# A change to a kernel

A Trainium2 kernel in raw Bass. Each change is traced through the code before it is run; then its result is given, and at the end why.

## The inputs

From the reference program:

~~~python
kernel_name = 'mk_conv_attn_hybrid_d4_conv_nchw256_r4_712b72'
~~~

The reference program's inputs, by name, type and shape:

~~~text
x: float32 [32, 64, 16, 16]
L0_conv_W: float32 [64, 4]
L0_conv_b: float32 [64]
L1_conv_Wq: float32 [64, 64]
L1_conv_bq: float32 [64]
L1_conv_Wkv: float32 [128, 64]
L1_conv_bkv: float32 [128]
L1_conv_Wproj: float32 [64, 64]
L1_conv_bproj: float32 [64]
L1_conv_dwc_w: float32 [8, 1, 5, 5]
L1_conv_dwc_b: float32 [8]
L1_conv_scale_param: float32 [1, 1, 64]
L2_attn_fc_w: float32 [64, 64]
L2_attn_fc_b: float32 [64]
L2_attn_score_w: float32 [64]
L2_ffn_gate_w: float32 [64, 16]
L2_ffn_gate_b: float32 [16]
L2_ffn_w1: float32 [16, 64, 128]
L2_ffn_w2: float32 [16, 64, 128]
L2_ffn_w3: float32 [16, 128, 64]
L3_attn_qkv_w: float32 [64, 1024]
L3_attn_qkv_b: float32 [1024]
L3_attn_lunchbox: float32 [64, 32]
L3_attn_proj_w: float32 [512, 64]
L3_attn_proj_b: float32 [64]
L3_ffn_gate_w: float32 [64, 16]
L3_ffn_gate_b: float32 [16]
L3_ffn_w1: float32 [16, 64, 128]
L3_ffn_w2: float32 [16, 64, 128]
L3_ffn_w3: float32 [16, 128, 64]
~~~

## The kernel

This version passes the check below. Parts that the changes do not touch are left out, as marked.

~~~python
from contextlib import ExitStack
import numpy as np
import concourse.bass as bass
from concourse import mybir
F32 = mybir.dt.float32
F32R = mybir.dt.float32r
ALU = mybir.AluOpType
ACT = mybir.ActivationFunctionType
AX = mybir.AxisListType
B, C, HH, WW = 32, 64, 16, 16
N = HH * WW
P = 128
Q = B // 2
NT = Q * 2 * 2
NH, HD = 8, C // 8
KS = 5
E, HID = 16, 128
H3 = 8
G = 4
QG = Q // G
# ... lines 21 to 24 left out
    def then(ins):
        n[0] += 1
        ins.then_inc(sem, 1)
        eng.wait_ge(sem, n[0])
# ... lines 29 to 38 left out
        def sb(name, shape, dt=F32):
            return st.enter_context(nc.sbuf_tensor(name, shape, dt))
        ps = st.enter_context(nc.psum_tensor("n_ps", [P, 8, BANK], F32))
# ... lines 42 to 60 left out
        small, big_w, x_in = sem("n_small"), sem("n_bigw"), [sem(f"n_x{g}") for g in range(G)]
        pe_ready, mv_ready, gm_ready, var_ready, sd_ready = (
            sem("n_pe"), sem("n_mv"), sem("n_gm"), sem("n_var"), sem("n_sd"))
        scale_in, bias_in, exp_in, exp_out, ln_in, ln_out = (sem("n_" + n) for n in ("sc", "bi", "ei", "eo", "li", "lo"))
        wt_ready, rowk_ps, later, norm_ready = sem("n_wt"), sem("n_rkp"), sem("n_later"), sem("n_nr")
        own_v, own_p, zeroed = sem("n_ownv"), sem("n_ownp"), sem("n_zero")
        sely_in, turned, rowk_sb, band_ps = (sem("n_" + n) for n in ("sy", "tu", "rks", "bp"))
# ... lines 68 to 226 left out
def stage_qkv(nc, sem, A, K, xn, wqkv, brow, rows2, rowk, sely, mask, bp, epsv, T, QKf, V, FM, S):
    with ExitStack() as st:
        def sb(name, shape, dt=F32):
            return st.enter_context(nc.sbuf_tensor(name, shape, dt))
        ps = st.enter_context(nc.psum_tensor("q_ps", [P, 8, BANK], F32))
# ... lines 232 to 244 left out
        def rows(ap):
            return ap.rearrange("p (r c) -> p r c", c=C)
        def of_depth(t, par, d):
            return t[:, :, par, 0:2 * C].rearrange("p q (b c) -> p q b c", c=C)[:, :, :, d * NH:(d + 1) * NH]
        with nc.Block() as block:
# ... lines 250 to 362 left out
            def _(pool):
# ... lines 364 to 370 left out
            def _(dve):
                then = counter(dve, own_v)
                for g in range(G + 3):
# ... lines 374 to 388 left out
                    if 0 <= g - 2 < G:
# ... lines 390 to 392 left out
                        dve.tensor_tensor(n2[:, r], n2[:, r], n6[:, r], ALU.mult).then_inc(f_ready, 1)
                        scale(dve, g - 2, 0)
def stage_attend(nc, sem, A, K, Xc, QKf, V, FM, wproj, mask, bp, X, WR, XD, zeros, zeroed, weights_in):
    with ExitStack() as st:
        def sb(name, shape, dt=F32):
            return st.enter_context(nc.sbuf_tensor(name, shape, dt))
        ps = st.enter_context(nc.psum_tensor("a_ps", [P, 8, BANK], F32))
# ... lines 400 to 408 left out
        nd_mm, y_ready, yf_ready, t_mm, o_ready, pr_mm, pr_ev = (
            sem("a_" + n) for n in ("nm", "yr", "yf", "tm", "or", "pm", "pe"))
        zeros_set = sem("a_zs")
        with nc.Block() as block:
            @block.sync
            def _(sp):
# ... lines 415 to 421 stand in the diff
                def kv(q):
                    if q >= 2:
                        pe.wait_ge(kv_ev, q - 1)
# ... lines 425 to 448 left out
                def turn(q):
                    if q == 0:
                        pe.wait_ge(qt_ev, Q // 2)
                    if q >= 2:
                        pe.wait_ge(o_ready, q - 1)
                    pe.wait_ge(yf_ready, q + 1)
                    for par in range(2):
                        ins = pe.transpose(ps[:, 2 + q % 2, par * P:(par + 1) * P], yf[:, q % 2, par], K["ident"][:])
                    ins.then_inc(t_mm, 1)
# ... lines 458 to 475 left out
            def _(act):
# ... lines 477 to 486 left out
            def _(pool):
# ... lines 488 to 494 left out
            def _(dve):
# ... lines 496 to 524 left out
    def __init__(self, nc, sem, st, tag, X, out, done, room=None, sq=None):
        self.X, self.out, self.done = X, out, done
        self.xm = st.enter_context(nc.sbuf_tensor(tag + "xm", [P, Q, 2, 2 * C], F32))[:] if room is None else room
        self.sq = st.enter_context(nc.sbuf_tensor(tag + "sq", [P, 2, QG * 4 * C], F32))[:] if sq is None else sq
# ... lines 529 to 536 left out
    def rows(self, t, g):
        return self.flat(t, g).rearrange("p (r c) -> p r c", c=C)
# ... lines 539 to 585 left out
    def part_vector(self, dve, then, part, more=lambda g: None):
        groups = (2 * part, 2 * part + 1)
        for step in (self.sum, lambda dve, then, g: self.center(dve, g), self.variance, self.normalize):
            for g in groups:
                step(dve, then, g)
        for g in groups:
            more(g)
# ... lines 593 to 608 left out
        ln, k = ln_of(), NT // G
        return [(ln.rows(ln.xm if xn is None else xn, g), ln.rows(ln.xm, g), ln.r[:, g * k:(g + 1) * k].unsqueeze(2).to_broadcast([P, k, C]))]
    return out
def stage_pool(nc, sem, A, K, X, LW):
    with ExitStack() as st:
        def sb(name, shape, dt=F32):
            return st.enter_context(nc.sbuf_tensor(name, shape, dt))
        ps = st.enter_context(nc.psum_tensor("p_ps", [P, 8, BANK], F32))
        H = sb("p_h", [P, Q, 2, 2 * C])
# ... lines 618 to 633 left out
        normed, ht_mm, ht_ev, w_mm, w_ev, fc_mm, tanh_done, e_mm = (
            sem("p_" + n) for n in ("normed", "htm", "hte", "wm", "we", "fc", "tanh", "em"))
        exp_in, exp_out, a_ready, spread, scanned = (sem("p_" + n) for n in ("xi", "xo", "ar", "sp", "sc"))
        weighed = [sem(f"p_wg{par}") for par in range(2)]
        ln = LayerNorm(nc, sem, st, "p_", X, plain_norm_out(lambda: ln, H), normed)
        def by_batch(t, par):
            return t[:, :, par, :].rearrange("p q (b c) -> p c q b", b=2)
        with nc.Block() as block:
# ... lines 642 to 645 left out
            def add(eng, par):
                eng.wait_ge(scanned, par + 1)
                rows = X[:, :, par, :].rearrange("p q (b c) -> p q b c", b=2)
                eng.tensor_tensor(rows, rows, BH[:, par].rearrange("p (c q b) -> p q b c", q=Q, b=2), ALU.add)
            @block.sync
            def _(sp):
# ... lines 652 to 661 left out
            def _(pool):
# ... lines 663 to 669 left out
            def _(pe):
# ... lines 671 to 692 left out
            def _(act):
# ... lines 694 to 708 left out
            def _(dve):
# ... lines 710 to 713 left out
                for b2 in range(2):
                    rows = slice(b2 * C, b2 * C + C)
# ... lines 716 to 724 left out
                dve.tensor_tensor(dd[:, :, 0, :], m[:, :, 0:B], m[:, :, 1:B + 1], ALU.subtract).then_inc(exp_in, 1)
                dve.tensor_tensor(dd[:, :, 1, :], e[:], m[:, :, 1:B + 1], ALU.subtract).then_inc(exp_in, 1)
                dve.wait_ge(exp_out, 1)
# ... lines 728 to 734 left out
                dve.tensor_tensor(co[:, :, 0, :], co[:, :, 0, :], s[:, :, 0:B], ALU.mult).then_inc(a_ready, 1)
                weigh(dve, 0)
                dve.wait_ge(weighed[0], 1)
                for par in range(2):
                    dve.wait_ge(spread, par + 1)
                    dve.wait_ge(weighed[par], 1)
                    dve.tensor_tensor_scan(BH[:, par], AE[:, par], BH[:, par], 0.0, ALU.mult, ALU.add
                                           ).then_inc(scanned, 1)
                add(dve, 1)
BS = 256
# ... lines 745 to 784 stand in the diff
        self.blk = sb("blk", [P, 4, E])
        self.own = sb("own", [P, NBLK, E])
        self.ownf = sb("ownf", [P, NBLK])
        self.slotf = sb("slotf", [P, TH])
    def blocks_room(self, st, sem, outlives):
        def sb(name, shape, dt=F32):
            return st.enter_context(self.nc.sbuf_tensor(self.L + name, shape, dt))
        def sems(*names):
# ... lines 793 to 861 stand in the diff
                                        bass.IndirectOffsetOnAxis(self.slot[:, part, k, t:t + 1], 0)
# ... lines 863 to 1033 stand in the diff
            then(dve.scalar_tensor_tensor(out=key[:], in0=key[:], scalar=-64.0, in1=iota,
                                          op0=ALU.mult, op1=ALU.add))
            then(dve.tensor_reduce(m[:, 5], key[:], AX.X, ALU.min))
            if k == 1:
                dve.tensor_tensor(m[:, 2], m[:, 1], m[:, 0], ALU.subtract).then_inc(self.exp_in, 1)
# ... lines 1039 to 1042 left out
        dve.tensor_tensor(by_tile(self.tot[:]), one1[:], key[:], ALU.add).then_inc(self.counted, 1)
        dve.wait_ge(self.exp_out, part + 1)
# ... lines 1045 to 1062 left out
        for k, one in ((0, one1), (1, key)):
            then(dve.tensor_tensor(lg[:], one[:], by_tile(self.off[:]), ALU.mult))
            then(dve.tensor_reduce(self.slotf[:], lg[:], AX.X, ALU.add))
            dve.tensor_copy(self.slot[:, part, k], self.slotf[:]).then_inc(self.slotted, 1)
            dve.wait_ge(self.slotted, 2 * part + k + 1)
        wide_b = [P, NBLK, E]
        then(dve.tensor_tensor(self.own[:], blk[:, 1].unsqueeze(1).to_broadcast(wide_b),
# ... lines 1070 to 1121 stand in the diff
    def combine_quarter(self, dve, then, part, j):
        TQ = TH // 4
        dve.wait_ge(self.gathered[part * 4 + j], 16 * 2 * TQ)
        t0 = part * TH + j * TQ
        x = self.X[:].rearrange("p q a (b c) -> p (q a b) c", b=2)[:, t0:t0 + TQ]
        for k in range(2):
            y = self.GY[part][:, k, j * TQ:(j + 1) * TQ]
            share = self.mx[:, part, 4 + k, j * TQ:(j + 1) * TQ].unsqueeze(2).to_broadcast([P, TQ, C])
            then(dve.tensor_tensor(y, y, share, ALU.mult))
            then(dve.tensor_tensor(x, x, y, ALU.add))
def stage_mixture(nc, sem, mix, first, ready, weights_in, outlives=None):
# ... lines 1133 to 1147 stand in the diff
                pool.wait_ge(*ready)
                for part in range(first, PARTS):
                    mix.scatter(pool, part)
                for part in range(PARTS - 1):
                    mix.gather(pool, part)
            @block.tensor
# ... lines 1154 to 1170 stand in the diff
                        mix.combine(dve, then, part)
def load_linear(sp, A, LW, loaded):
    weights = A["L3_attn_qkv_w"].rearrange("c (s a h d) -> s a c h d", s=2, a=2, d=C)
    bias = A["L3_attn_qkv_b"].rearrange("(s a h d) -> s a d h", s=2, a=2, d=C)
    for k in range(2):
        rows = slice(k * C, (k + 1) * C)
        for s in range(2):
            for a in range(2):
                sp.dma_start(LW["wraw"][rows, s, :, a, :], weights[s, a]).then_inc(loaded, 16)
        sp.dma_start(LW["bq"][rows], bias[0, k], allow_slow_non_contiguous=True).then_inc(loaded, 16)
        sp.dma_start(LW["bv"][rows], bias[1, k], allow_slow_non_contiguous=True).then_inc(loaded, 16)
        sp.dma_start(LW["lb"][rows], A["L3_attn_lunchbox"]).then_inc(loaded, 16)
        sp.dma_start(LW["praw"][rows], A["L3_attn_proj_w"].rearrange("(j d) o -> d j o", d=C)).then_inc(loaded, 16)
        sp.dma_start(LW["pbias"][rows], A["L3_attn_proj_b"].rearrange("(o a) -> o a", a=1)).then_inc(loaded, 16)
    sp.wait_ge(loaded, 16 * 18)
def stage_linear(nc, sem, A, K, X, WR, weights_in, LW, mix, mix_next):
    SCALE = 1.0 / 8.0
    BC = 4
    NC3 = B // BC
    KP = NC3 // PARTS
    BP = B // PARTS
    HP = H3 // 2
    with ExitStack() as st:
        def sb(name, shape, dt=F32):
            return st.enter_context(nc.sbuf_tensor("l_" + name, shape, dt))
        ps = st.enter_context(nc.psum_tensor("l_ps", [P, 8, BANK], F32))
        xn = sb("xn", [P, B // PARTS, 2, C])
        xT = sb("xT", [P, B // PARTS, P])
        sx = sb("sx", [P, B])
        pwb = sb("pwb", [P, H3, 2, C])
        twin = sb("twin", [P, C])
        wraw, praw, pbias, bq, bv, lb = (LW[n] for n in ("wraw", "praw", "pbias", "bq", "bv", "lb"))
# ... lines 1203 to 1209 stand in the diff
        v_mm, v_ev, o_mm, o_ev, t_mm, t_ev = (sem("l_" + n) for n in ("vm", "ve", "om", "oe", "tm", "te"))
        def out(g):
            k = NT // G
            pairs = []
            for par in range(2):
# ... lines 1215 to 1217 left out
                pairs.append((dst, src, r.unsqueeze(3).to_broadcast([P, QG, 2, C])))
            return pairs
        ln = LayerNorm(nc, sem, st, "l_", X, out, normed,
                       room=xT[:].rearrange("p b n -> p (b n)").rearrange("p (q a c) -> p q a c", a=2, c=2 * C))
# ... lines 1222 to 1232 stand in the diff
                mix_next.load_gate(sp)
                load_weights(sp, A, "L3_ffn", WR, weights_in)
            @block.gpsimd
            def _(pool):
# ... lines 1237 to 1239 left out
            def _(pe):
                def channel_major(k):
                    pe.wait_ge(normed, k // 2 + 1)
# ... lines 1243 to 1255 left out
                def value(k, h):
# ... lines 1257 to 1261 left out
                    for par in range(2):
                        rows = slice(par * C, (par + 1) * C)
# ... lines 1264 to 1277 left out
                def turn(k, step):
                    b, par = step // 2, step % 2
                    if step == 0:
                        pe.wait_ge(o_ev, 4 * (k + 1))
                        if k >= 2:
                            pe.wait_ge(t_ev, 2 * (k - 1))
                    ins = pe.matmul(ps[:, 6 + k % 2, step * C:(step + 1) * C],
                                    oT[:, k % 2, b, par].rearrange("p a h m -> p (a h m)"), twin[:], start=True, stop=True)
                    if step == 7:
                        ins.then_inc(t_mm, 1)
                def tokens(part):
# ... lines 1289 to 1295 stand in the diff
                    sums(part)
                    for k in range(part * KP - 1, (part + 1) * KP + 1):
                        for step in range(H3):
# ... lines 1299 to 1304 left out
                    if part == 0:
                        pe.wait_ge(v_ev, KP * HP * 2)
                        pe.wait_ge(o_ev, 4 * KP)
                        pe.wait_ge(t_ev, 2 * KP)
# ... lines 1309 to 1311 left out
            def _(act):
                def out_rows(k):
# ... lines 1314 to 1318 left out
                    for a in range(2):
                        rows = slice(a * C, (a + 1) * C)
# ... lines 1321 to 1324 left out
                def tokens(part):
                    ln.part_scalar(act, part)
                    for k in range(part * KP, (part + 1) * KP):
                        act.wait_ge(xt_mm, k + 1)
                        for u in range(2):
                            ins = act.copy(xT[:, 4 * (k % KP) + 2 * u:4 * (k % KP) + 2 * u + 2].rearrange("p b (j m) -> p b j m", j=4),
                                           ps[:, k % 2, 2 * u * P:2 * (u + 1) * P].rearrange("p (b m j) -> p b j m", b=2, j=4))
                        ins.then_inc(xt_ev, 1)
# ... lines 1333 to 1340 left out
            def _(dve):
                then = counter(dve, own_v)
                def prepare():
                    dve.memset(oT[:], 0.0).then_inc(w_ready, 1)
                    then(dve.memset(pwb[:], 0.0))
                    for k in range(2):
                        rows = slice(k * C, (k + 1) * C)
                        dve.tensor_copy(pwb[rows, :, k, :], praw[rows]).then_inc(w_ready, 1)
                    dve.tensor_tensor(twin[:], K["ident"][:, 0:C], K["ident"][:, C:P], ALU.add).then_inc(w_ready, 1)
# ... lines 1350 to 1352 left out
                def gains(part):
                    b = slice(part * BP, (part + 1) * BP)
                    dve.wait_ge(xt_ev, (part + 1) * KP)
                    dve.tensor_reduce(sx[:, b], xT[:], AX.X, ALU.add).then_inc(sx_ready, 1)
# ... lines 1357 to 1360 left out
                def value(k, h):
# ... lines 1362 to 1364 left out
                    for par in range(2):
                        dve.wait_ge(v_mm, 2 * n + par + 1)
                        dve.scalar_tensor_tensor(
# ... lines 1368 to 1370 left out
                            op0=ALU.add, op1=ALU.mult).then_inc(v_ev, 1)
# ... lines 1372 to 1377 left out
                def last_rows():
                    mix.combine(dve, then, PARTS - 1)
                for part in range(PARTS):
                    if part == 0:
# ... lines 1382 to 1388 stand in the diff
                    for k in range(part * KP, (part + 1) * KP):
                        for h in range(HP):
                            value(k, h)
# ... lines 1392 to 1395 left out
def stage_out(nc, sem, K, X, out, mix):
    with ExitStack() as st:
        ps = st.enter_context(nc.psum_tensor("o_ps", [P, 4, BANK], F32))
        Y = st.enter_context(nc.sbuf_tensor("o_y", [P, Q, N], F32))
        mm, ev, stored, added = (sem("o_" + n) for n in ("mm", "ev", "st", "ad"))
        out_v = out.rearrange("(q b) c y w -> (b c) q (y w)", b=2)
        with nc.Block() as block:
            @block.gpsimd
            def _(pool):
                mix.gather(pool, PARTS - 1)
            @block.tensor
            def _(pe):
# ... lines 1408 to 1419 left out
            def _(act):
# ... lines 1421 to 1423 left out
            def _(dve):
# ... lines 1425 to 1428 left out
            def _(sp):
                for k in range(Q // 2):
                    sp.wait_ge(ev, k + 1)
                    sp.dma_start(out_v[:, 2 * k:2 * k + 2, :], Y[:, 2 * k:2 * k + 2, :]).then_inc(stored, 16)
                sp.wait_ge(stored, 16 * (Q // 2))
def build(nc, A, out):
    with ExitStack() as ctx:
        def sb(name, shape, dt=F32):
            return ctx.enter_context(nc.sbuf_tensor(name, shape, dt))
# ... lines 1438 to 1443 left out
            nc.all_engine_barrier()
            used[:] = keep
        X = sb("X", [P, Q, 2, 2 * C])
# ... lines 1447 to 1453 stand in the diff
            def tmp(name, shape, dt=F32):
                return st.enter_context(nc.sbuf_tensor(name, shape, dt))
            Xc = tmp("Xc", [P, Q, N])
# ... lines 1457 to 1461 left out
            with ExitStack() as st2:
                xn = st2.enter_context(nc.sbuf_tensor("xn0", [P, Q, N], F32))
# ... lines 1464 to 1470 left out
                stage_norm(nc, sem, A, K, Xc, xn, wqkv, brow, rows2, wproj, rowk, sely, epsv, T)
                stage_qkv(nc, sem, A, K, xn, wqkv, brow, rows2, rowk, sely, mask, bp, epsv, T, QKf, V, FM,
                          S=X[:].rearrange("p (g q) a c -> p g (q a c)", g=2))
            WR = ctx.enter_context(nc.sbuf_tensor("WR", [P, E, WC], F32, side="right"))
            zeros = ctx.enter_context(nc.sbuf_tensor("zeros", [P, 4 * P], F32, side="right"))
            stage_attend(nc, sem, A, K, Xc, QKf, V, FM, wproj, mask, bp, X, WR, XD, zeros, zeroed, weights_in)
# ... lines 1477 to 1523 left out
def kernel(**inputs):
# ... lines 1525 to 1528 left out
    for name, a in [(n, inputs[n]) for n in _INS] + list(shape_constants().items()):
        a = np.ascontiguousarray(a)
        arrays[f"in_{name}"] = a
        A[name] = nc.dram_tensor(f"in_{name}", a.shape, mybir.dt.from_np(a.dtype), kind="ExternalInput").ap()
# ... lines 1533 to 1536 left out
~~~

## The check

Each version is built for the chip and then run in the instruction-level simulator with its race detector on. The run must end, and the outputs must be finite and agree with the reference within bounds. A version can fail by a data race, a semaphore race, a deadlock, NaN or inf, wrong values, a read of memory that it has not written, or a refusal by the build. The simulator fills memory that was never written with NaN and refuses most reads of bytes that still belong to an earlier tile.

## Change 1, to the kernel above

~~~diff
--- before.py
+++ after.py
@@ -415,7 +415,7 @@
                 load_weights(sp, A, "L2_ffn", WR, weights_in)
                 sp.wait_ge(zeros_set, 1)
                 for part in range(PARTS):
-                    rows = XD[part].rearrange("(p a b) c -> p a (b c)", p=P, b=4)
+                    rows = XD[part].rearrange("(p a b) c -> p a (b c)", p=P, b=8)
                     sp.dma_start(rows, zeros[:].unsqueeze(1).to_broadcast(rows.shape)).then_inc(zeroed, 16)
             @block.tensor
             def _(pe):
@@ -745,40 +745,44 @@
 PARTS = 2
 TH = NT // PARTS
 UNIT = 2
+SB = 4
+BSB = BS // SB
 NU = -(-(2 * TH * P // BS + E - 1) // UNIT)
 NBLK = NU * UNIT
 WC = 2 * HID + C
+I32 = mybir.dt.int32
 class Mixture:
     def __init__(self, nc, sem, kept, A, K, X, L, WR, XD, YD, GY_last):
         def sb(name, shape, dt=F32):
             return kept.enter_context(nc.sbuf_tensor(L + name, shape, dt))
         self.nc, self.A, self.K, self.X, self.L, self.WR, self.XD, self.YD = nc, A, K, X, L, WR, XD, YD
         self.mx = sb("mx", [P, PARTS, 6, TH])
-        self.slot = sb("slot", [P, PARTS, 2, TH], mybir.dt.int32)
-        self.owner = sb("owner", [P, PARTS, NU, UNIT], mybir.dt.int32)
-        self.gw, self.gb, self.gwr = sb("gw", [P, E]), sb("gb", [P, E]), sb("gwr", [P, 2, E], F32R)
-        self.HL = [None] * PARTS
+        self.slot = sb("slot", [P, PARTS, 2, TH], I32)
+        self.owner = sb("owner", [P, PARTS, NBLK], I32)
+        self.gw, self.gb = sb("gw", [P, E]), sb("gb", [P, E])
+        self.XN = [None] * PARTS
         self.GY = [None] * (PARTS - 1) + [GY_last]
         def sems(*names):
             return [sem(L + n) for n in names]
-        self.g_loaded, self.gw_split, self.normed = sems("gl", "gs", "nm")
-        self.hi, self.lo, self.tr_mm, self.tr_ev, self.lg_mm, self.exp_in, self.exp_out = sems(
-            "hi", "lo", "tm", "te", "lm", "xi", "xo")
+        self.g_loaded, self.normed = sems("gl", "nm")
+        self.tr_mm, self.tr_ev, self.lg_mm, self.lg_out, self.exp_in, self.exp_out = sems("tm", "te", "lm", "lv", "xi", "xo")
         self.counted, self.ranked, self.owned, self.slotted = sems("cn", "rk", "ow", "sl")
         self.scattered = sems(*(f"sc{h}" for h in range(PARTS)))
         self.gathered = sems(*(f"ga{j}" for j in range(PARTS * 4)))
         self.ln = LayerNorm(nc, sem, kept, L, X, plain_norm_out(lambda: self.ln, None), self.normed, room=0, sq=0)
-    def routing_room(self, st, tag, parts, ps, xm=None, sq=None, **lent):
+    def tiles_room(self, st, tag, parts):
+        self.ln.xm = st.enter_context(self.nc.sbuf_tensor(self.L + tag + "xm", [P, len(parts) * Q // PARTS, 2, 2 * C], F32))[:]
+        for part in parts:
+            tiles = self.ln.xm.rearrange("p q a (b c) -> p (q a b) c", b=2)
+            self.XN[part] = tiles[:, part % len(parts) * TH:(part % len(parts) + 1) * TH]
+    def routing_room(self, st, tag, ps, sq=None, **lent):
         def sb(name, shape, dt=F32):
             if name in lent:
                 return lent[name]
             return st.enter_context(self.nc.sbuf_tensor(self.L + tag + name, shape, dt))
         self.ps = ps
-        self.ln.xm = sb("xm", [P, Q // PARTS, 2, 2 * C])[:] if xm is None else xm
         self.ln.sq = sb("sq", [P, 2, QG * 4 * C])[:] if sq is None else sq
-        for part in parts:
-            self.HL[part] = sb(f"hl{part}", [P, TH, 2, C])
-        self.XS = sb("xs", [P, 4, 4 * P], F32R)
+        self.XT = sb("xt", [P, 4, 4 * P])
         self.lg, self.key, self.one1 = sb("lg", [P, TH, E]), sb("key", [P, TH, E]), sb("one1", [P, TH, E])
         self.tot, self.cum, self.off = sb("tot", [P, E, TH], F32R), sb("cum", [P, E, TH]), sb("off", [P, E, TH])
         self.nbk = sb("nbk", [P, E, TH * P // BS])
@@ -793,69 +797,56 @@
             return [sem(self.L + n) for n in names]
         self.GY = [(outlives or st).enter_context(self.nc.sbuf_tensor(f"{self.L}gy{h}", [P, 2, TH, C], F32))
                    for h in range(PARTS - 1)] + self.GY[-1:]
-        self.xb = sb("xb", [P, 4, 4, P])
-        self.xt = sb("xt", [P, 2, UNIT * BS], F32R)
-        self.wb = sb("wb", [P, 4, UNIT, WC])
-        self.wr = sb("wr", [P, 4, 2, UNIT, WC], F32R)
-        self.gate = sb("gate", [P, 2, UNIT * BS])
-        self.hid = sb("hid", [P, 2, UNIT * BS])
-        self.hh = sb("hh", [P, 2, UNIT * BS], F32R)
-        self.hlo = sb("hlo", [P, 2, UNIT * BS], F32R)
-        self.yb = sb("yb", [P, 4, 4 * C])
+        self.xb = sb("xb", [P, 4, SB * C])
+        self.xc = sb("xc", [P, 2, 2, P])
+        self.wr = sb("wr", [P, 3, UNIT, 2 * HID])
+        self.gate = sb("gate", [P, 2, 2, BS])
+        self.hid = sb("hid", [P, 2, UNIT, 2, P])
+        self.yb = sb("yb", [P, 4, SB * C])
         self.own_v, = sems("ov")
-        self.x_in, self.w_in, self.stored = (sems(*(f"{n}{j}" for j in range(4))) for n in ("xl", "wl", "ys"))
-        self.turned, self.xt_out, self.up1, self.up2, self.down = sems("bt", "bx", "b1", "b2", "bd")
-        self.w_hi, self.w_lo, self.silu, self.prod, self.h_hi, self.h_lo, self.y_out = sems(
-            "wh", "wo", "si", "pr", "hh_", "ho", "yo")
-    def free(self, eng, sem, part, n, depth):
-        if isinstance(n, int) and n < depth:
-            if part:
-                eng.wait_ge(sem, part * NU)
-        else:
-            eng.wait_ge(sem, part * NU + n - depth + 1)
-    def steps(self, eng, body):
-        for n in range(8):
-            body(n, n % 4, n // 4)
-        last = (NU - 3) // 4
-        with eng.Fori(2, last) as i:
-            for j in range(4):
-                body(i * 4 + j, j, i)
-        for n in range(4 * last, NU):
-            body(n, n % 4, n // 4)
-    def filled(self, part, j, i):
-        return 16 * (part * ((NU + 3 - j % 4) // 4) + i + j // 4 + 1)
-    def unit_rows(self, t, n):
-        rows = t.rearrange("(n b p s) c -> n p b (s c)", b=UNIT, p=P, s=BS // P)
-        return rows[bass.ds(n, 1)].rearrange("n p b c -> p (n b) c")
+        self.x_in, self.stored = (sems(*(f"{n}{j}" for j in range(4))) for n in ("xl", "ys"))
+        self.w_act, self.w_dve = sems("wa", "wv")
+        self.turned, self.xc_out, self.up, self.silu, self.prod, self.down, self.y_out = sems(
+            "bt", "bx", "bu", "si", "pr", "bd", "yo")
     def load_gate(self, sp):
         for k in range(2):
             sp.dma_start(self.gw[k * C:(k + 1) * C, :], self.A[self.L + "_gate_w"]).then_inc(self.g_loaded, 16)
         sp.dma_start(self.gb[:], self.A[self.L + "_gate_b"].rearrange("(a c) -> a c", a=1).to_broadcast([P, E])
                      ).then_inc(self.g_loaded, 16)
     def sync(self, sp):
+        def load(n):
+            part = n // NU
+            if n % NU == 0:
+                sp.wait_ge(self.scattered[part], 16 * 2 * TH)
+            if n >= 4:
+                sp.wait_ge(self.turned, n - 3)
+            rows = self.XD[part].rearrange("(n p s) c -> n p (s c)", p=P, s=SB)
+            sp.dma_start(self.xb[:, n % 4], rows[n % NU]).then_inc(self.x_in[n % 4], 16)
+        def store(n):
+            sp.wait_ge(self.y_out, n + 1)
+            rows = self.YD[n // NU].rearrange("(n b p s h) c -> n s p b (h c)", b=UNIT, p=BSB, s=2, h=2)
+            for s in range(2):
+                sp.dma_start(rows[n % NU, s], self.yb[s * BSB:(s + 1) * BSB, n % 4].rearrange("p (b x) -> p b x", b=UNIT)
+                             ).then_inc(self.stored[n % 4], 16)
         for part in range(PARTS):
-            def fetch(n, j, i):
-                self.free(sp, self.w_lo, part, n, 4)
-                owners = self.owner[0:1, part, bass.ds(n, 1)].rearrange("p n b -> p (n b)")
-                _, experts = self.nc.values_load_multi_w_load_instructions(
-                    owners, engines=[mybir.EngineType.SP], min_val=0, max_val=E - 1)
-                for b in range(UNIT):
-                    sp.dma_start(self.wb[:, j, b:b + 1], self.WR[:, bass.ds(experts[b], 1)]).then_inc(self.w_in[j], 16)
-            sp.wait_ge(self.owned, part + 1)
-            self.steps(sp, fetch)
+            for n in range(NU + 4):
+                if n < NU:
+                    load(part * NU + n)
+                if n >= 4:
+                    store(part * NU + n - 4)
         for j in range(4):
-            sp.wait_ge(self.stored[j], 16 * PARTS * ((NU + 3 - j) // 4))
+            sp.wait_ge(self.stored[j], 32 * ((PARTS * NU + 3 - j) // 4))
     def scatter(self, pool, part):
         for k in range(2):
             pool.wait_ge(self.slotted, 2 * part + k + 1)
             for t in range(TH):
                 pool.indirect_dma_start(self.XD[part], bass.IndirectOffsetOnAxis(self.slot[:, part, k, t:t + 1], 0),
-                                        self.HL[part][:, t].rearrange("p a c -> p (a c)"), None
+                                        self.XN[part][:, t], None
                                         ).then_inc(self.scattered[part], 16)
     def gather(self, pool, part):
         if part < PARTS - 1:
             for j in range(4):
-                pool.wait_ge(self.stored[j], 16 * (part + 1) * ((NU + 3 - j) // 4))
+                pool.wait_ge(self.stored[j], 32 * (((part + 1) * NU + 3 - j) // 4))
         for t in range(TH):
             for k in range(2):
                 pool.indirect_dma_start(self.GY[part][:, k, t], None, self.YD[part],
@@ -863,171 +854,136 @@
                                         ).then_inc(self.gathered[part * 4 + t // (TH // 4)], 16)
     def route_tensor(self, pe, part, between=lambda: None):
         ps, K = self.ps, self.K
-        TG, KG = NT // G, NT // G // 4
-        for g in (2 * part, 2 * part + 1):
-            pe.wait_ge(self.lo, g + 1)
-            for k in range(g * KG, (g + 1) * KG):
-                if k >= 2:
-                    pe.wait_ge(self.tr_ev, k - 1)
-                for u in range(4):
-                    ins = pe.transpose(ps[:, k % 2, u * P:(u + 1) * P],
-                                       self.HL[part][:, (4 * k + u) % TH].rearrange("p a c -> p (a c)"), K["ident"][:])
-                ins.then_inc(self.tr_mm, 1)
-            pe.wait_ge(self.gw_split, 2)
-            for t in range(g * TG, (g + 1) * TG):
-                pe.wait_ge(self.tr_ev, t // 4 + 1)
-                ins = pe.matmul(ps[:, 2 + t // TG, t % TG * 2 * E:(t % TG + 1) * 2 * E],
-                                self.XS[:, t // 4 % 4, t % 4 * P:(t % 4 + 1) * P],
-                                self.gwr[:].rearrange("p a e -> p (a e)"), start=True, stop=True)
-                if t % 4 == 3:
-                    ins.then_inc(self.lg_mm, 1)
+        for k in range(4 * part, 4 * part + 4):
+            pe.wait_ge(self.normed, k // 2 + 1)
+            if k >= 2:
+                pe.wait_ge(self.tr_ev, k - 1)
+            for u in range(4):
+                i = 8 * (k % 4) + 2 * u
+                ins = pe.transpose(ps[:, k % 2, u * P:(u + 1) * P],
+                                   self.XN[part][:, i:i + 2].rearrange("p t c -> p (t c)"), K["ident"][:])
+            ins.then_inc(self.tr_mm, 1)
+        pe.wait_ge(self.g_loaded, 48)
+        if part:
+            pe.wait_ge(self.lg_out, part)
+        for i in range(TH):
+            pe.wait_ge(self.tr_ev, 4 * part + i // 8 + 1)
+            half = slice(i % 2 * C, (i % 2 + 1) * C)
+            ins = pe.matmul(ps[:, 2 + i % 2, i // 2 * E:(i // 2 + 1) * E],
+                            self.XT[half, i // 8, i // 2 % 4 * P:(i // 2 % 4 + 1) * P], self.gw[half], start=True, stop=True)
+        ins.then_inc(self.lg_mm, 1)
         between()
         pe.wait_ge(self.counted, part + 1)
         m = self.tot[:].rearrange("p e t -> p (e t)")
         pe.matmul(ps[:, 6, :], K["upper"][:], m, start=True, stop=True)
         pe.matmul(ps[:, 7, :], K["ones"][:], m, start=True, stop=True).then_inc(self.ranked, 1)
         pe.wait_ge(self.slotted, 2 * part + 2)
+    def experts(self, eng, engine, n, b0, b1):
+        if n % NU == 0:
+            eng.wait_ge(self.owned, n // NU + 1)
+        owners = self.owner[0:1, n // NU, n % NU * UNIT + b0:n % NU * UNIT + b1]
+        _, found = self.nc.values_load_multi_w_load_instructions(owners, engines=[engine], min_val=0, max_val=E - 1)
+        return found
+    def stage(self, eng, engine, copy, n, b0, b1, done):
+        found = self.experts(eng, engine, n, b0, b1)
+        if n >= 3:
+            eng.wait_ge(self.up, n - 2)
+        for b in range(b0, b1):
+            ins = copy(self.wr[:, n % 3, b], self.WR[:, bass.ds(found[b - b0], 1), 0:2 * HID].rearrange("p a w -> p (a w)"))
+        ins.then_inc(done, 1)
     def tensor(self, pe):
         ps, K = self.ps, self.K
-        for part in range(PARTS):
-            def turn(n, j, i):
-                self.free(pe, self.xt_out, part, n, 2)
-                pe.wait_ge(self.x_in[j % 4], self.filled(part, j, i))
-                for s in range(4):
-                    ins = pe.transpose(ps[:, j % 2, s * P:(s + 1) * P], self.xb[:, j % 4, s], K["ident"][:])
-                ins.then_inc(self.turned, 1)
-            def up(n, j):
-                count = part * NU + n + 1
-                pe.wait_ge(self.xt_out, count)
-                pe.wait_ge(self.w_lo, count)
-                self.free(pe, self.silu, part, n, 2)
-                x = self.xt[:, j % 2]
-                for bank, c0, done in ((2, 0, self.up1), (4, HID, self.up2)):
-                    if bank == 4:
-                        self.free(pe, self.prod, part, n, 2)
-                    for b in range(UNIT):
-                        slots = slice(b * BS, (b + 1) * BS)
-                        for k in range(2):
-                            ins = pe.matmul(ps[:, bank + j % 2, slots], self.wr[:, j % 4, k, b, c0:c0 + HID], x[:, slots],
-                                            start=(k == 0), stop=(k == 1))
-                    ins.then_inc(done, 1)
-            def down(n, j):
-                self.free(pe, self.y_out, part, n, 2)
-                pe.wait_ge(self.h_lo, part * NU + n + 1)
-                for s in range(4):
-                    o = ps[:, 6 + j % 2, s * P:(s + 1) * P].rearrange("p (a c) -> p a c", a=2)
-                    for k, h in enumerate((self.hh, self.hlo)):
-                        ins = pe.matmul(o, h[:, j % 2, s * P:(s + 1) * P], self.wr[:, j % 4, :, s * P // BS, 2 * HID:WC],
-                                        start=(k == 0), stop=(k == 1))
-                ins.then_inc(self.down, 1)
-            def step(n, j, i):
-                if not isinstance(n, int) or n + 3 < NU:
-                    turn(n + 3, j + 3, i)
-                if not isinstance(n, int) or n + 2 < NU:
-                    up(n + 2, j + 2)
-                down(n, j)
-            for n in range(3):
-                turn(n, n, 0)
-            for n in range(2):
-                up(n, n)
-            self.steps(pe, step)
+        def turn(n):
+            if n >= 2:
+                pe.wait_ge(self.xc_out, n - 1)
+            pe.wait_ge(self.x_in[n % 4], 16 * (n // 4 + 1))
+            for s in range(2):
+                ins = pe.transpose(ps[:, n % 2, s * P:(s + 1) * P], self.xb[:, n % 4, s * P:(s + 1) * P], K["ident"][:])
+            ins.then_inc(self.turned, 1)
+        def up(n):
+            pe.wait_ge(self.xc_out, n + 1)
+            pe.wait_ge(self.w_act, n + 1)
+            pe.wait_ge(self.w_dve, n + 1)
+            if n >= 2:
+                pe.wait_ge(self.prod, n - 1)
+            for b in range(UNIT):
+                for w in range(2):
+                    for half in range(2):
+                        rows = slice(half * C, (half + 1) * C)
+                        ins = pe.matmul(ps[:, 2 + n % 2 * 2 + half, w * BS + b * P:w * BS + (b + 1) * P],
+                                        self.wr[rows, n % 3, b, w * HID:(w + 1) * HID],
+                                        self.xc[rows, n % 2, :, b * BSB:(b + 1) * BSB], start=True, stop=True)
+            ins.then_inc(self.up, 1)
+        def down(n, found):
+            if n >= 2:
+                pe.wait_ge(self.y_out, n - 1)
+            pe.wait_ge(self.prod, n + 1)
+            for b in range(UNIT):
+                for half in range(2):
+                    c0 = (2 * b + half) * C
+                    ins = pe.matmul(ps[:, 6 + n % 2, c0:c0 + C], self.hid[:, n % 2, b, half],
+                                    self.WR[:, bass.ds(found[b], 1), 2 * HID:WC], start=True, stop=True)
+            ins.then_inc(self.down, 1)
+        last = PARTS * NU
+        found = {}
+        for n in range(-2, last):
+            if n + 2 < last:
+                found[n + 2] = self.experts(pe, mybir.EngineType.PE, n + 2, 0, UNIT)
+                turn(n + 2)
+            if 0 <= n + 1 < last:
+                up(n + 1)
+            if n >= 0:
+                down(n, found.pop(n))
     def route_scalar(self, act, part, between=lambda: None):
         ln, ps = self.ln, self.ps
-        KG = NT // G // 4
-        groups = (2 * part, 2 * part + 1)
         ln.part_scalar(act, part)
-        for g in groups:
-            act.wait_ge(self.normed, g + 1)
-            act.copy(self.HL[part][:, g % 2 * 4 * KG:(g % 2 + 1) * 4 * KG, 0, :].bitcast(F32R), ln.rows(ln.xm, g)
-                     ).then_inc(self.hi, 1)
-        for k in range(2 * part * KG, 2 * (part + 1) * KG):
+        for k in range(4 * part, 4 * part + 4):
             act.wait_ge(self.tr_mm, k + 1)
-            if k >= 4:
-                act.wait_ge(self.lg_mm, k - 3)
-            act.copy(self.XS[:, k % 4], ps[:, k % 2, :]).then_inc(self.tr_ev, 1)
+            if part:
+                act.wait_ge(self.lg_mm, part)
+            act.copy(self.XT[:, k % 4], ps[:, k % 2, :]).then_inc(self.tr_ev, 1)
         between()
         act.wait_ge(self.exp_in, part + 1)
         act.activation(self.mx[:, part, 3], self.mx[:, part, 2], ACT.Exp).then_inc(self.exp_out, 1)
     def scalar(self, act):
         ps = self.ps
-        for part in range(PARTS):
-            def weights(n, j, i):
-                act.wait_ge(self.w_in[j % 4], UNIT * self.filled(part, j, i))
-                self.free(act, self.down, part, n, 4)
-                act.copy(self.wr[:, j % 4, 0], self.wb[:, j % 4]).then_inc(self.w_hi, 1)
-            def load(n, j):
-                self.free(act, self.turned, part, n, 4)
-                act.dma_start(self.xb[:, j % 4].rearrange("p (b s) c -> p b (s c)", b=UNIT),
-                              self.unit_rows(self.XD[part], n)).then_inc(self.x_in[j % 4], 16)
-            def tokens(n, j):
-                act.wait_ge(self.turned, part * NU + n + 1)
-                self.free(act, self.up2, part, n, 2)
-                act.copy(self.xt[:, j % 2], ps[:, j % 2, :]).then_inc(self.xt_out, 1)
-            def silu(n, j):
-                act.wait_ge(self.up1, part * NU + n + 1)
-                self.free(act, self.prod, part, n, 2)
-                act.activation(self.gate[:, j % 2], ps[:, 2 + j % 2, :], ACT.Silu).then_inc(self.silu, 1)
-            def halve(n, j):
-                act.wait_ge(self.prod, part * NU + n + 1)
-                self.free(act, self.down, part, n, 2)
-                act.copy(self.hh[:, j % 2], self.hid[:, j % 2]).then_inc(self.h_hi, 1)
-            def store(n, j):
-                act.wait_ge(self.y_out, part * NU + n + 1)
-                act.dma_start(self.unit_rows(self.YD[part], n), self.yb[:, j % 4].rearrange("p (b c) -> p b c", b=UNIT)
-                              ).then_inc(self.stored[j % 4], 16)
-            def step(n, j, i):
-                peeled = isinstance(n, int)
-                if not peeled or n + 4 < NU:
-                    load(n + 4, j + 4)
-                if not peeled or n + 3 < NU:
-                    weights(n + 3, j + 3, i)
-                    tokens(n + 3, j + 3)
-                if not peeled or n + 2 < NU:
-                    silu(n + 2, j + 2)
-                if not peeled or n + 1 < NU:
-                    halve(n + 1, j + 1)
-                if not peeled or n >= 1:
-                    store(n - 1, j + 3)
-            act.wait_ge(self.scattered[part], 16 * 2 * TH)
-            for n in range(4):
-                load(n, n)
-            for n in range(3):
-                weights(n, n, 0)
-                tokens(n, n)
-            for n in range(2):
-                silu(n, n)
-            halve(0, 0)
-            self.steps(act, step)
-            store(NU - 1, (NU - 1) % 4)
-    def split_gate(self, dve):
-        dve.wait_ge(self.g_loaded, 48)
-        dve.tensor_copy(self.gwr[:, 0], self.gw[:]).then_inc(self.gw_split, 1)
-        dve.wait_ge(self.gw_split, 1)
-        dve.tensor_tensor(self.gwr[:, 1], self.gw[:], self.gwr[:, 0].bitcast(F32), ALU.subtract
-                          ).then_inc(self.gw_split, 1)
+        def tokens(n):
+            act.wait_ge(self.turned, n + 1)
+            if n >= 2:
+                act.wait_ge(self.up, n - 1)
+            act.copy(self.xc[:, n % 2].rearrange("p s n -> p (s n)"), ps[:, n % 2, 0:2 * P]).then_inc(self.xc_out, 1)
+        def silu(n):
+            act.wait_ge(self.up, n + 1)
+            if n >= 2:
+                act.wait_ge(self.prod, n - 1)
+            bank = 2 + n % 2 * 2
+            act.activation(self.gate[:, n % 2], ps[:, bank:bank + 2, 0:BS], ACT.Silu).then_inc(self.silu, 1)
+        last = PARTS * NU
+        for n in range(-2, last):
+            if n + 2 < last:
+                tokens(n + 2)
+                self.stage(act, mybir.EngineType.Activation, act.copy, n + 2, 0, UNIT // 2, self.w_act)
+            if 0 <= n + 1 < last:
+                silu(n + 1)
     def route_vector(self, dve, then, part, between=lambda: None):
         nc, ln, ps, K, mx = self.nc, self.ln, self.ps, self.K, self.mx
         full = [P, TH, E]
         lg, key, one1, blk = self.lg, self.key, self.one1, self.blk
         iota = K["iota"][:, 0:E].unsqueeze(1).to_broadcast(full)
-        TG = NT // G
-        def low(g):
-            dve.wait_ge(self.hi, g + 1)
-            hl = self.HL[part][:, g % 2 * TG:(g % 2 + 1) * TG]
-            dve.tensor_tensor(hl[:, :, 1, :], ln.rows(ln.xm, g), hl[:, :, 0, :], ALU.subtract).then_inc(self.lo, 1)
         def by_tile(t):
             return t.rearrange("p e t -> p t e")
-        ln.part_vector(dve, then, part, low)
+        ln.part_vector(dve, then, part)
         between()
         m = mx[:, part]
         def wide(k):
             return m[:, k].unsqueeze(2).to_broadcast(full)
-        dve.wait_ge(self.lg_mm, (part + 1) * TH // 4)
-        both = ps[:, 2 + 2 * part:4 + 2 * part, :].rearrange("p g (t a e) -> p g t a e", a=2, e=E)
-        by_group = lg[:].rearrange("p (g t) e -> p g t e", g=2)
-        then(dve.tensor_tensor(by_group, both[:, :, :, 0],
-                               self.gb[:].unsqueeze(1).unsqueeze(1).to_broadcast([P, 2, TG, E]), ALU.add))
-        then(dve.tensor_tensor(by_group, by_group, both[:, :, :, 1], ALU.add))
+        if part == 0:
+            dve.wait_ge(self.g_loaded, 48)
+        dve.wait_ge(self.lg_mm, part + 1)
+        both = ps[:, 2:4, 0:TH // 2 * E].rearrange("p a (t e) -> p t a e", e=E)
+        dve.tensor_tensor(lg[:].rearrange("p (t a) e -> p t a e", a=2), both,
+                          self.gb[:].unsqueeze(1).unsqueeze(1).to_broadcast([P, TH // 2, 2, E]), ALU.add).then_inc(self.lg_out, 1)
+        dve.wait_ge(self.lg_out, part + 1)
         for k, one in ((0, one1), (1, key)):
             then(dve.tensor_reduce(m[:, k], lg[:], AX.X, ALU.max))
             then(dve.tensor_tensor(key[:], lg[:], wide(k), ALU.is_equal))
@@ -1070,52 +1026,34 @@
                                K["iota"][:, 0:NBLK].unsqueeze(2).to_broadcast(wide_b), ALU.is_le))
         then(dve.tensor_reduce(self.ownf[:], self.own[:], AX.X, ALU.add))
         then(dve.tensor_scalar(self.ownf[:], self.ownf[:], float(E - 1), None, ALU.min))
-        dve.tensor_copy(self.owner[:, part].rearrange("p n b -> p (n b)"), self.ownf[:]).then_inc(self.owned, 1)
+        dve.tensor_copy(self.owner[:, part], self.ownf[:]).then_inc(self.owned, 1)
     def vector(self, dve, then):
         ps = self.ps
-        for part in range(PARTS):
-            def weights(n, j):
-                dve.wait_ge(self.w_hi, part * NU + n + 1)
-                dve.tensor_tensor(self.wr[:, j % 4, 1], self.wb[:, j % 4], self.wr[:, j % 4, 0].bitcast(F32),
-                                  ALU.subtract).then_inc(self.w_lo, 1)
-            def product(n, j):
-                dve.wait_ge(self.silu, part * NU + n + 1)
-                dve.wait_ge(self.up2, part * NU + n + 1)
-                self.free(dve, self.h_lo, part, n, 2)
-                dve.tensor_tensor(self.hid[:, j % 2], self.gate[:, j % 2], ps[:, 4 + j % 2, :], ALU.mult
-                                  ).then_inc(self.prod, 1)
-            def rest(n, j):
-                dve.wait_ge(self.h_hi, part * NU + n + 1)
-                dve.tensor_tensor(self.hlo[:, j % 2], self.hid[:, j % 2], self.hh[:, j % 2].bitcast(F32),
-                                  ALU.subtract).then_inc(self.h_lo, 1)
-            def result(n, j, i):
-                dve.wait_ge(self.down, part * NU + n + 1)
-                if not isinstance(n, int) or n >= 4:
-                    dve.wait_ge(self.stored[j % 4], self.filled(part, j, i) - 16)
-                elif part:
-                    dve.wait_ge(self.stored[j % 4], 16 * ((NU + 3 - j) // 4))
-                y = ps[:, 6 + j % 2, :].rearrange("p (s a c) -> p s c a", s=4, a=2)
-                dve.tensor_reduce(self.yb[:, j % 4].rearrange("p (s c) -> p s c", c=C), y, AX.X, ALU.add
-                                  ).then_inc(self.y_out, 1)
-            def step(n, j, i):
-                peeled = isinstance(n, int)
-                if peeled and n >= 1:
-                    result(n - 1, (j + 3) % 4, (n - 1) // 4)
-                if not peeled:
-                    result(n - 1, (j + 3) % 4, i if j else i - 1)
-                if not peeled or n + 3 < NU:
-                    weights(n + 3, j + 3)
-                if not peeled or n + 2 < NU:
-                    product(n + 2, j + 2)
-                if not peeled or n + 1 < NU:
-                    rest(n + 1, j + 1)
-            for n in range(3):
-                weights(n, n)
-            for n in range(2):
-                product(n, n)
-            rest(0, 0)
-            self.steps(dve, step)
-            result(NU - 1, (NU - 1) % 4, (NU - 1) // 4)
+        def product(n):
+            dve.wait_ge(self.silu, n + 1)
+            if n >= 2:
+                dve.wait_ge(self.down, n - 1)
+            bank = 2 + n % 2 * 2
+            parts = "p h (b c) -> p h b c"
+            dve.tensor_tensor(self.hid[:, n % 2].rearrange("p b h c -> p h b c"), self.gate[:, n % 2].rearrange(parts, c=P),
+                              ps[:, bank:bank + 2, BS:2 * BS].rearrange(parts, c=P), ALU.mult).then_inc(self.prod, 1)
+        def result(n):
+            dve.wait_ge(self.down, n + 1)
+            if n >= 4:
+                dve.wait_ge(self.stored[n % 4], 32 * (n // 4))
+            dve.tensor_copy(self.yb[:, n % 4], ps[:, 6 + n % 2, 0:SB * C]).then_inc(self.y_out, 1)
+        def weights(n):
+            self.stage(dve, mybir.EngineType.DVE, dve.tensor_copy, n, UNIT // 2, UNIT, self.w_dve)
+        last = PARTS * NU
+        for n in range(2):
+            weights(n)
+        product(0)
+        for n in range(last):
+            if n + 2 < last:
+                weights(n + 2)
+            if n + 1 < last:
+                product(n + 1)
+            result(n)
     def combine(self, dve, then, part):
         for j in range(4):
             self.combine_quarter(dve, then, part, j)
@@ -1133,15 +1071,13 @@
     with ExitStack() as st:
         ps = st.enter_context(nc.psum_tensor(mix.L + "ps", [P, 8, BANK], F32))
         mix.blocks_room(st, sem, outlives)
-        mix.routing_room(st, "m", range(first, PARTS), ps[:], xm=mix.GY[0][:, 0].rearrange("p t c -> p (t c)").rearrange(
-            "p (q a c) -> p q a c", a=2, c=2 * C),
-            own=mix.GY[0][:, 1].rearrange("p t c -> p (t c)")[:, 0:NBLK * E].rearrange("p (n e) -> p n e", e=E))
+        mix.tiles_room(st, "m", range(first, PARTS))
+        mix.routing_room(st, "m", ps[:])
         with nc.Block() as block:
             @block.sync
             def _(sp):
                 if not first:
                     mix.load_gate(sp)
-                sp.wait_ge(*weights_in)
                 mix.sync(sp)
             @block.gpsimd
             def _(pool):
@@ -1154,17 +1090,20 @@
             def _(pe):
                 for part in range(first, PARTS):
                     mix.route_tensor(pe, part)
+                pe.wait_ge(*weights_in)
                 mix.tensor(pe)
             @block.scalar
             def _(act):
                 for part in range(first, PARTS):
                     mix.route_scalar(act, part)
+                act.wait_ge(*weights_in)
                 mix.scalar(act)
             @block.vector
             def _(dve):
                 then = counter(dve, mix.own_v)
                 for part in range(first, PARTS):
-                    mix.route_vector(dve, then, part, (lambda: None) if part else (lambda: mix.split_gate(dve)))
+                    mix.route_vector(dve, then, part)
+                dve.wait_ge(*weights_in)
                 mix.vector(dve, then)
                 if outlives is None:
                     for part in range(PARTS - 1):
@@ -1203,7 +1142,6 @@
         ls = sb("ls", [P, 1])
         gain = sb("gain", [P, HP, B])
         vg = sb("vg", [P, 2, 2, HP, BC * P])
-        rxs = sb("rxs", [P, 5, BC * P], F32R)
         oT = sb("oT", [P, 2, BC, 2, 2, HP, 16])
         own_v, normed, w_ready = (sem("l_" + n) for n in ("ov", "nm", "wr"))
         xt_mm, xt_ev, g_mm, sx_ready = (sem("l_" + n) for n in ("xm", "xe", "gm", "sx"))
@@ -1222,11 +1160,10 @@
         def lend(t, a, b):
             return t[:, a * TH * E:(a + 1) * TH * E].rearrange("p (x y) -> p x y", x=b)
         vgf = vg[:].rearrange("p k a h n -> p (k a h n)")
-        mix_next.routing_room(st, "l", range(1), ps[:], sq=ln.sq, xs=rxs[:, 0:4],
+        mix_next.tiles_room(st, "l", range(1))
+        mix_next.routing_room(st, "l", ps[:], sq=ln.sq,
                               **{name: lend(vgf, k, TH) for k, name in enumerate(("lg", "key", "one1"))},
-                              **{name: lend(vgf, k + 3, E) for k, name in enumerate(("cum", "off"))},
-                              tot=rxs[:, 4].rearrange("p (e t) -> p e t", e=E),
-                              xm=xn[:].rearrange("p b a c -> p (b a c)").rearrange("p (q a c) -> p q a c", a=2, c=2 * C))
+                              **{name: lend(vgf, k + 3, E) for k, name in enumerate(("cum", "off"))})
         with nc.Block() as block:
             @block.sync
             def _(sp):
@@ -1289,7 +1226,7 @@
                     for k in range(part * KP, (part + 1) * KP):
                         channel_major(k)
                 def next_tokens():
-                    pe.wait_ge(mix_next.tr_ev, 2 * KP)
+                    pe.wait_ge(mix_next.tr_ev, 4)
                     tokens(1)
                 tokens(0)
                 for part in range(PARTS):
@@ -1382,7 +1319,6 @@
                         ln.part_vector(dve, then, 0)
                         prepare()
                     else:
-                        mix_next.split_gate(dve)
                         mix_next.route_vector(dve, then, 0, last_rows)
                         ln.part_vector(dve, then, 1)
                     gains(part)
@@ -1447,7 +1383,7 @@
         K = {"ident": sb("ident", [P, P]), "iota": sb("iota", [P, NBLK]),
              "fill": sb("fill", [P, TH * P // BS]), "reset": sb("reset", [P, E * TH]),
              "upper": sb("upper", [P, P], F32R), "ones": sb("ones", [P, P], F32R)}
-        XD = [nc.dram_tensor(f"blocks_x{h}", (NBLK * BS, P), F32, kind="Internal").ap() for h in range(PARTS)]
+        XD = [nc.dram_tensor(f"blocks_x{h}", (NBLK * BS, C), F32, kind="Internal").ap() for h in range(PARTS)]
         YD = [nc.dram_tensor(f"blocks_y{h}", (NBLK * BS, C), F32, kind="Internal").ap() for h in range(PARTS)]
         zeroed, weights_in = nc.alloc_semaphore(name="zeroed"), nc.alloc_semaphore(name="weights_in")
         with ExitStack() as st:
~~~

### Trace

1. The diff in order.
   - Zero fill of `XD`: `b=8`; `XD` becomes `(NBLK*BS, C)`.
   - Constants: `SB`, `BSB` and `I32`; `owner` is flattened to `NBLK`.
   - `gwr`, `HL`, `XS` and the hi/lo semaphores go; `XN`, `XT` and `lg_out` arrive; `tiles_room` takes over `ln.xm`.
   - `blocks_room`: new `xb`, `xc`, `wr` (3 slots), `gate`, `hid`, `yb`; semaphores `w_act`, `w_dve`, `turned`, `xc_out`, `up`, `silu`, `prod`, `down`, `y_out`.
   - `sync` now loads `xb` and stores `yb`; weights come from SBUF `WR` through `experts` and `stage`.
   - `scatter` and `gather`: new source, new `stored` counts.
   - `route_tensor`, `route_scalar`, `route_vector`: gate matmul in fp32 on 64-row halves, banks 2 and 3.
   - `tensor`, `scalar`, `vector`: straight loops over both parts.
   - `stage_mixture`: `weights_in` waits move to PE, ACT and DVE. `stage_linear`: `rxs` goes, and the `tr_ev` wait becomes 4.

2. Constants. Q = 16, NT = 64, TH = 32. `2*TH*P//BS` = 8192/256 = 32; plus 15 is 47; halved upward gives NU = 24. NBLK = 48, and `last = PARTS * NU` = 48.

3. Zero fill. `XD[part]` has 12288 rows of 64. With p=128 and b=8, a = 12 and (b c) = 512, which equals the 4*P columns of `zeros`. The 12288 rows are all covered, and one increment of 16 per part remains. This closes.

4. Space. In `stage_linear`, `hl0` (16384 B) and `rxs` (10240 B) go; `xm` (8192 B), `xt` (8192 B) and `tot` (2048 B) come. In `blocks_room` the old `wb` and `wr` took 30720 B, against 6144 B for the new `wr`. Both stages shrink.

5. Routing. Group g is normalised in `ln.xm`; how `flat` maps g into a half-size or full-size tile is in left-out lines. PE waits `normed` at k//2+1: k=0 gives 1, k=7 gives 4. Tile i is at `XT[:, i//8, i//2%4*P]`, half i%2; the transpose for k, u starts at tile 8*(k%4)+2u, which agrees. Could two row tiles share a bank? Even i uses rows 0-63 and bank 2, odd i rows 64-127 and bank 3, so the collision that the Trainium skill's PSUM page describes for different row tiles in one bank × quadrant does not arise. In part 1, `XT` reuse waits `lg_mm` 1 and bank reuse waits `lg_out` 1.

6. `next_tokens` waits `tr_ev` 4. Part 0 now makes exactly four copies, k=0 to 3, so banks 0 and 1 are drained before `tokens(1)`.

7. Layout of a unit. `xb` partition p holds slots 4p to 4p+3; block 0 is p 0-63, block 1 is p 64-127. The transpose of 128 columns puts (half, c) on partitions. `up` takes `rows` by half and writes bank `2 + n%2*2 + half`; again each half has its own bank. `hid[b, half]` columns are (s, p), `down` gives `yb` partition (s, p) and columns (b, half, c), and the store view `(n b p s h) c` restores slot 4p+2s+h. The values agree.

8. Do the 2-D matmul outputs fit the 3-D `xc` and `WR` operands? The counts are 128 against 2×64, and 64 against 1×64. Elements match; what the builder asks beyond that is not printed.

9. Store counts. Each unit makes two DMAs, so 32. `gather(0)` waits 32*6 on each `stored[j]`. Could the store of unit 24 fill the count while unit 20 is still landing? `result(24)` waits `stored[0]` ≥ 192 before `y_out` reaches 25, and `store(24)` needs 25. The increments therefore stay apart.

10. `wr` slots. `stage(n)` waits `up` ≥ n-2, so `up(n-3)` has finished with slot n%3. `up(n)` waits both `w_act` and `w_dve` at n+1. `product(n)` waits `down` ≥ n-1 before it reuses `hid`, and `up(n)` waits `prod` ≥ n-1 before it reuses its banks.

11. Order of SP in `sync` against PE, first trips. SP issues load 0 to 3, then load 4 (`turned` ≥ 1), store 0 (`y_out` ≥ 1), load 5, store 1. PE does turn 0; turn 1, up 0; turn 2, up 1, down 0. Load 5 stands behind store 0, and PE needs load 5 only at n=3, after down 0. Progress is made. In a middle trip, load 12 stands behind store 7; PE needs it at n=10, after down 7 to 9. This also closes.

12. The seam between the parts. SP's loop is `for n in range(NU + 4)` inside `for part`. At n=23 it issues load 23 and store 19. Then n=24, 25, 26, 27 hold only store 20, 21, 22 and 23, and load 24 comes first in part 1. PE's loop runs globally, `range(-2, last)`. At PE n=21 it does turn 23, up 22, down 21, so `y_out` can reach 22 and store 21 goes out.

13. Next, PE n=22. `n + 2 < last` holds (24 < 48), so `turn(24)` comes before `up(23)` and `down(22)`. It waits `self.x_in[0]` ≥ 16*(24//4+1) = 112. Loads 0, 4, 8, 12, 16 and 20 have given 96; only load 24 gives the rest.

14. SP is then at n=26: `store(22)` waits `y_out` ≥ 23. That increment is in `result(22)`, which waits `down` ≥ 23. `down(22)` stands behind `turn(24)` on PE. The wait is in SP's own stream, so load 24 cannot be issued ahead of store 22.

15. Could another engine break the ring? `x_in[0]` is incremented only in `load`, `y_out` only in `result`, `down` only in `down`. ACT and DVE only follow `turned`, `up` and `silu`. No issuer stands outside the ring: store 22 → result 22 → down 22 → turn 24 → load 24 → store 22. Routing counts do not enter; the unit counts are static.

16. Weighing. Layouts, banks and semaphore counts agree, with the operand shapes of step 8 left as a small build risk. The ring of steps 12 to 15 holds on every schedule and is met in the first mixture stage at unit 24. The forecast is a deadlock: SP, PE, ACT and DVE stop at the seam between part 0 and part 1.

Verdict before the run: it deadlocks (chance of passing: 3 in 100).

### Result

The version deadlocked.

~~~text
DeadlockException: Deadlock detected!
simulate(): machine quiescent with 9 timeline(s) still parked — deadlock:
  Core 0: PE waits for SP, SP waits for DVE, DVE waits for ACT, ACT waits for PE.
  Core 0: PE is stuck at I-4094 (Matmult, kernel.py:901): L2_ffnxl0 (Sem154) is 96 and must be >= 112. SP I-1867 (DMACopy, kernel.py:824) would add 16, but comes 5 instructions after I-1860, where SP is stuck; 5 more instructions would add to it.
  Core 0: SP is stuck at I-1860 (DMACopy, kernel.py:829): L2_ffnyo (Sem170) is 22 and must be >= 23. DVE I-7472 (TensorCopy, kernel.py:1044) would add 1, but comes 3 instructions after I-7468, where DVE is stuck; 25 more instructions would add to it.
  Core 0: DVE is stuck at I-7468 (EventSemaphore, just before kernel.py:1038): L2_ffnsi (Sem167) is 23 and must be >= 24. ACT I-6133 (Activation, kernel.py:960) would add 1, but comes 8 instructions after I-6110, where ACT is stuck; 24 more instructions would add to it.
  Core 0: ACT is stuck at I-6110 (EventSemaphore, just before kernel.py:954): L2_ffnbt (Sem164) is 24 and must be >= 25. PE I-4095 (Matmult, kernel.py:901) would add 1, but comes 1 instruction after I-4094, where PE is stuck; 23 more instructions would add to it.
  Core 0: PL is stuck at I-2384 (EventSemaphore, just before kernel.py:852): L2_ffnys2 (Sem160) is 160 and must be >= 192. SP I-1860 (DMACopy, kernel.py:829) would add 16, but SP is stuck at it; 13 more instructions would add to it.
~~~

## Trying a fix

Steps 12 to 15 already found this ring. PE at L2_ffnxl0, 96 of 112, is `turn(24)`; SP at L2_ffnyo, 22 of 23, is `store(22)`, five instructions before load 24. `sync` needs one load and store pipeline running across both parts.

~~~diff
--- before.py
+++ after.py
@@ -829,10 +829,10 @@
                 sp.dma_start(rows[n % NU, s], self.yb[s * BSB:(s + 1) * BSB, n % 4].rearrange("p (b x) -> p b x", b=UNIT)
                              ).then_inc(self.stored[n % 4], 16)
-        for part in range(PARTS):
-            for n in range(NU + 4):
-                if n < NU:
-                    load(part * NU + n)
-                if n >= 4:
-                    store(part * NU + n - 4)
+        last = PARTS * NU
+        for n in range(last + 4):
+            if n < last:
+                load(n)
+            if n >= 4:
+                store(n - 4)
         for j in range(4):
             sp.wait_ge(self.stored[j], 32 * ((PARTS * NU + 3 - j) // 4))
~~~

Load 24 now follows store 19, which needs only `y_out` 20, so `turn(24)` can pass before `down(22)`. `load(24)` waits for `scattered[1]`, and Pool issues both scatters before `gather(0)`, so no new ring forms. The `stored` and `x_in` totals stay the same. The remaining risk is a fault hidden behind unit 24: a value or race in the later stages, whose `flat` and Pool lines are left out. Passing is likely. Chance of passing: 83 in 100.

The patched version passed the check.

The run confirms that the one loop in `sync` clears the seam and that nothing behind it fails the check; the patched version was not run on a chip. The patch cures the fault and keeps look-ahead across the parts. It puts stores 20 to 23 behind the `scattered[1]` wait in `load(24)`. Bounding look-ahead per part on PE, ACT and DVE is another place. "already found this ring" is loose: step 15 closes it through `down(22)`, the message through DVE and ACT.

## Why change 1 failed

The deciding rule comes from the code: each stream's waits block what follows it in that stream. Before the change, PE, ACT and DVE also looped per part, with look-ahead bounded by `n + 3 < NU` and the like. A chip would hang too: the ring is made of semaphore waits, and the Trainium skill's hang page names an unsatisfiable set of waits as a usual cause of kernel hangs.

The trace in hindsight. The forecast was right, and steps 12 to 14 decided it.

Step 15 is false in "ACT and DVE only follow `turned`, `up` and `silu`": `result` also waits `down` and `stored`, and `silu(n)` waits `prod`. More to the point, ACT and DVE are two links of the reported ring, with PE and SP: DVE stops at `product(23)`, ahead of `result(22)`, and ACT at `tokens(24)`, ahead of `silu(23)`. The trace's own ring through `down(22)` also holds in the code.

Step 8's doubt about operand shapes is settled for the build, since the program ran. Step 5 left `flat` to omitted lines; the patched version keeps that code and passes.

To carry over. When a producer drains its stores at a part boundary while its consumers loop across it, run the first look-ahead unit past the boundary by hand and check whether the producer's next load stands behind a store that needs work queued after that look-ahead on any consumer engine.
